# A change to a kernel

A Trainium2 kernel in Tile for eight cores. Each change is traced through the code before it is run; then its result is given, and at the end why.

## The inputs

From the reference program:

~~~python
kernel_name = 'mk_prb_d2_jaxref_r8_f4cc2d'
~~~

The reference program's inputs, by name, type and shape, before any split over the cores:

~~~text
L0_attn_hidden_states: bfloat16 [1, 1024, 512]
L0_attn_q_a_w: bfloat16 [512, 192]
L0_attn_q_a_norm_w: bfloat16 [192]
L0_attn_q_b_w: bfloat16 [192, 6144]
L0_attn_kv_a_w: bfloat16 [512, 128]
L0_attn_kv_a_norm_w: bfloat16 [64]
L0_attn_kv_b_w: bfloat16 [64, 8192]
L0_attn_o_w: bfloat16 [4096, 512]
L0_attn_idx_wq_w: bfloat16 [512, 2048]
L0_attn_idx_wk_w: bfloat16 [512, 128]
L0_attn_idx_weights_w: bfloat16 [512, 16]
L0_ffn_w1: bfloat16 [1376, 512]
L0_ffn_w3: bfloat16 [1376, 512]
L0_ffn_w2: bfloat16 [512, 1376]
L0_ffn_lora_A1: bfloat16 [16, 512]
L0_ffn_lora_B1: bfloat16 [1376, 16]
L0_ffn_lora_A3: bfloat16 [16, 512]
L0_ffn_lora_B3: bfloat16 [1376, 16]
L0_ffn_lora_A2: bfloat16 [16, 1376]
L0_ffn_lora_B2: bfloat16 [512, 16]
L1_attn_Wq: bfloat16 [512, 512]
L1_attn_Wkv: bfloat16 [512, 256]
L1_attn_Wo: bfloat16 [512, 512]
L1_attn_bo: bfloat16 [512]
L1_ffn_inter_w: bfloat16 [512, 2048]
L1_ffn_inter_b: bfloat16 [2048]
L1_ffn_output_w: bfloat16 [2048, 512]
L1_ffn_output_b: bfloat16 [512]
~~~

## The kernel

This version passes the check below. Parts that the changes do not touch are left out, as marked.

~~~python
import ml_dtypes
import numpy as np
import concourse.bass as bass
from concourse import mybir
BF = mybir.dt.bfloat16
F32 = mybir.dt.float32
H16 = mybir.dt.float16
A = mybir.AluOpType
AF = mybir.ActivationFunctionType
AX = mybir.AxisListType
# ... lines 11 to 21 stand in the diff
        "L0_attn_kv_b_w": (None, ALL),
        "L0_attn_o_w": (ALL, None),
        "L0_ffn_w1": (ALL, None),
        "L0_ffn_w3": (ALL, None),
        "L0_ffn_w2": (ALL, None),
        "L0_ffn_lora_B1": (ALL, None),
        "L0_ffn_lora_B3": (ALL, None),
        "L0_ffn_lora_B2": (ALL, None),
    }
def _tables():
    p = np.arange(128)
    bft = np.zeros((8, 128, 1024 + 1024 + 16 + 128), np.float32)
    f32t = np.zeros((8, 128, 128), np.float32)
    inv = 1.0 / 10000.0 ** (np.arange(0, 64, 2, dtype=np.float32) / 64)
    for c in range(8):
        pos = 128 * (p // 16) + 16 * c + p % 16
        k = np.arange(1024)
        bft[c, :, 0:1024] = np.where(k[None, :] <= pos[:, None], 0.0, -1e30)
        bft[c, :, 1024:2048] = np.where(k[None, :] <= pos[:, None], 0.0, 2e30)
        bft[c, :, 2048:2064] = (p[:, None] <= 16 * c + np.arange(16)[None, :]).astype(np.float32)
        ang = pos[:, None].astype(np.float32) * inv[None, :].astype(np.float32)
        cs, sn = np.cos(ang), np.sin(ang)
        tab = np.concatenate([cs, cs, -sn, sn], 1)
        bft[c, :, 2064:2192] = tab
# ... lines 46 to 49 left out
        for q in range(32):
            mg[:, g, q] = (q == 8 * (g % 4) + n8 % 8)
    cb = np.concatenate([np.eye(128, dtype=np.float32), mg.reshape(128, 512)], 1)
    io = np.broadcast_to(np.arange(8, dtype=np.float32), (128, 8)).copy()
    b16 = ml_dtypes.bfloat16
    return bft.astype(b16), f32t, cb.astype(b16), io
def kernel(tc, ins, outs):
    nc = tc.nc
    PE, V, S, G, SY = nc.tensor, nc.vector, nc.scalar, nc.gpsimd, nc.sync
    out = outs[0]
    bft_np, f32t_np, cb_np, io_np = _tables()
    d_bft = nc.inline_tensor(bft_np, name="tab_bf")
    d_f32 = nc.inline_tensor(f32t_np, name="tab_f32")
    d_cb = nc.inline_tensor(cb_np, name="tab_c")
    d_io = nc.inline_tensor(io_np, name="tab_io")
    def I(n):
# ... lines 66 to 74 stand in the diff
            tag = tag or TAGS.get(name)
            if tag:
                kw["tag"] = tag
            if bufs:
                kw["bufs"] = bufs
            return sb.tile(shape, dt, name=name, **kw)
        def psA(name="psa"):
            return pA.tile([128, 512], F32, name=name, tag="a")
        def psS(name="pss"):
            return pS.tile([128, 2, 512], F32, name=name, tag="s")
        def cpy(e, o, i):
            if e is S:
                S.activation(o, i, AF.Copy)
            else:
                e.tensor_copy(o, i)
# ... lines 90 to 94 left out
        S.dma_start(out=cb[:], in_=d_cb[:, :])
        ident = cb[:, 0:128]
        wp = t([128, 4, 448], BF, "wp")
        wiw = t([128, 4, 16], BF, "wiw")
        S.dma_start(out=wp[:, :, 128:256], in_=I("L0_attn_idx_wk_w").rearrange("(k p) n -> p k n", p=128))
        SY.dma_start(out=wp[:, :, 0:128], in_=I("L0_attn_kv_a_w").rearrange("(k p) n -> p k n", p=128))
        S.dma_start(out=wiw[:], in_=I("L0_attn_idx_weights_w").rearrange("(k p) n -> p k n", p=128))
        SY.dma_start(out=wp[:, :, 256:448], in_=I("L0_attn_q_a_w").rearrange("(k p) n -> p k n", p=128))
# ... lines 103 to 110 left out
        kb = t([64, 1024], BF, "kb")
# ... lines 112 to 114 left out
        S.dma_start(out=qb0[:], in_=I("L0_attn_q_b_w")[0:128, :])
        S.dma_start(out=qb1[:], in_=I("L0_attn_q_b_w")[128:192, :])
        S.dma_start(out=kb[:], in_=I("L0_attn_kv_b_w"))
        G.dma_start(out=nq0[:], in_=I("L0_attn_q_a_norm_w")[0:128].unsqueeze(1))
        G.dma_start(out=nq1[:], in_=I("L0_attn_q_a_norm_w")[128:192].unsqueeze(1))
        G.dma_start(out=nkv[:], in_=I("L0_attn_kv_a_norm_w").unsqueeze(1))
        bft = t([128, 2192], BF, "bft")
        SY.dma_start(out=bft[:], in_=d_bft[:, :, :][bass.ds(pid, 1)])
        cbias, pbias = bft[:, 0:1024], bft[:, 1024:2048]
        wo0 = t([128, 4, 512], BF, "wo0")
        SY.dma_start(out=wo0[:], in_=I("L0_attn_o_w").rearrange("(h p) n -> p h n", p=128))
        w13 = t([128, 2, 2, 512], BF, "w13")
        lA = t([16, 2, 512], BF, "lA")
        lB = t([128, 2, 2, 16], BF, "lB")
        for i, n in enumerate(["L0_ffn_w1", "L0_ffn_w3"]):
            SY.dma_start(out=w13[:, i, 0, :], in_=I(n)[0:128, :])
            SY.dma_start(out=w13[0:44, i, 1, :], in_=I(n)[128:172, :])
        for i in range(2):
            SY.dma_start(out=lA[:, i, :], in_=I("L0_ffn_lora_A%d" % (1 + 2 * i)))
            SY.dma_start(out=lB[:, i, 0, :], in_=I("L0_ffn_lora_B%d" % (1 + 2 * i))[0:128, :])
            SY.dma_start(out=lB[0:44, i, 1, :], in_=I("L0_ffn_lora_B%d" % (1 + 2 * i))[128:172, :])
        w2 = t([64, 1376], BF, "w2")
        SY.dma_start(out=w2[:], in_=I("L0_ffn_w2"))
        lA2 = t([16, 1376], BF, "lA2")
        lB2 = t([64, 16], BF, "lB2")
        SY.dma_start(out=lA2[:], in_=I("L0_ffn_lora_A2"))
        SY.dma_start(out=lB2[:], in_=I("L0_ffn_lora_B2"))
# ... lines 142 to 146 left out
        G.memset(ones[:], 1.0)
        cap = t([128, 1], F32, "cap")
        G.memset(cap[:], 3e38)
        G.memset(cap[0:16, :], -1e29)
        dmk = t([128, 32], BF, "dmk")
        G.memset(dmk[:, 0:16], 0.0)
        def allgather(dst, src, stream):
            with tc.collective(replica_groups=RG, shared_outs=[dst], sems=1, stream=stream) as cc:
                (rs,) = cc.sems
                inc = cc.remote_dma_broadcast_einops(dst, src, remote_sem=rs, repeat="R p f -> S p R f")
                cc.wait_inc(rs, inc, acquire=[dst])
# ... lines 158 to 166 left out
        def rms(x, n, tag):
# ... lines 168 to 170 left out
            S.activation(r[:, 1:2], r[:, 0:1], AF.Sqrt, scale=1.0 / n, bias=eps[:])
            V.reciprocal(r[:, 2:3], r[:, 1:2])
            return r[:, 2:3]
        def transpose4(src, dst, e=V):
            ps = psA()
            for k in range(4):
                PE.matmul(ps[:, 128 * k:128 * k + 128], lhsT=src[:, 128 * k:128 * k + 128], rhs=ident, start=True, stop=True)
# ... lines 178 to 181 left out
        xf = t([128, 512], F32, "xf", tag="f4a")
        xn = t([128, 512], H16, "xn")
        xnl = t([128, 512], H16, "xnl", tag="f4b")
        V.tensor_scalar(xf[:], xo[:], mu, rstd, A.subtract, A.mult)
        S.activation(xn[:], xf[:], AF.Copy)
        V.tensor_tensor(xnl[:], xf[:], xn[:], A.subtract)
        xnT = t([128, 4, 128], H16, "xnT")
        xlT = t([128, 4, 128], H16, "xlT", tag="f4c")
        transpose4(xn, xnT, S)
        transpose4(xnl, xlT, V)
        pp = psA("pp")
        for k in range(4):
            PE.matmul(pp[:, 0:448], lhsT=xnT[:, k, :], rhs=wp[:, k, :], start=k == 0, stop=k == 3, skip_group_check=True)
        for k in range(4):
            PE.matmul(pp[:, 128:256], lhsT=xlT[:, k, :], rhs=wp[:, k, 128:256], start=False, stop=k == 3, skip_group_check=True)
# ... lines 197 to 205 left out
        V.tensor_tensor(kt[:, 0], kview, C2, A.mult)
        V.tensor_tensor(kt[:, 1, 0], kview[:, 1], S2[:, 0], A.mult)
        V.tensor_tensor(kt[:, 1, 1], kview[:, 0], S2[:, 1], A.mult)
        V.tensor_tensor(krow[:, 64:128].rearrange("p (two i) -> p two i", two=2), kt[:, 0], kt[:, 1], A.add)
        V.tensor_scalar(krow[:, 0:64], pp[:, 0:64], kr, None, A.mult)
        qr_ = rms(pp[:, 256:448], 192, "q")
        qn = t([128, 192], H16, "qn")
        V.tensor_scalar(qn[:], pp[:, 256:448], qr_, None, A.mult)
        iqT = t([128, 2, 16, 16, 8], H16, "iqT")
        def iq_head(hq):
            ps = psA()
            for hh in range(4):
                h = 4 * hq + hh
                for k in range(4):
                    for i, xx in enumerate((xnT, xlT)):
                        PE.matmul(ps[:, 128 * hh:128 * hh + 128], lhsT=wiq[:, k, 128 * h:128 * h + 128], rhs=xx[:, k, :], start=k + i == 0, stop=k + i == 4)
            return ps
        def iq_evac(hq, ps):
            pv = ps[:].rearrange("p (h g e) -> p g h e", h=4, e=8)
            hs = slice(4 * hq, 4 * hq + 4)
            S.activation(iqT[:, 0, :, hs, :], pv, AF.Copy)
            V.tensor_tensor(iqT[:, 1, :, hs, :], pv, iqT[:, 0, :, hs, :], A.subtract)
        ps = psA()
        PE.matmul(ps[:, 0:128], lhsT=krow[:], rhs=ident, start=True, stop=True)
        for i in range(2):
            PE.matmul(ps[:, 128 + 128 * i:256 + 128 * i], lhsT=ikrow[:, i], rhs=ident, start=True, stop=True)
# ... lines 232 to 234 left out
        allgather(eA[:], mA[:], "A")
        p0 = iq_head(0)
        iq_evac(0, p0)
        ps = psA()
        PE.matmul(ps[:, 0:128], lhsT=qn[:, 0:128], rhs=ident, start=True, stop=True)
        PE.matmul(ps[0:64, 128:256], lhsT=qn[:, 128:192], rhs=ident, start=True, stop=True)
        qlT0 = t([128, 128], H16, "qlT0")
        qlT1 = t([64, 128], H16, "qlT1")
        S.activation(qlT0[:], ps[:, 0:128], AF.Copy)
        S.activation(qlT1[:], ps[0:64, 128:256], AF.Copy)
        V.tensor_scalar(qb0[:], qb0[:], nq0[:], None, A.mult)
        V.tensor_scalar(qb1[:], qb1[:], nq1[:], None, A.mult)
        V.tensor_scalar(kb[:], kb[:], nkv[:], None, A.mult)
        p1 = iq_head(1)
        kbT = t([128, 4, 2, 64], BF, "kbT")
        ps = psA()
        for h in range(4):
            for v in range(2):
                PE.matmul(ps[:, (2 * h + v) * 64:(2 * h + v) * 64 + 64], lhsT=kb[:, h * 256 + v * 128:h * 256 + v * 128 + 128], rhs=ident[0:64, 0:64], start=True, stop=True)
        V.tensor_copy(kbT[:].rearrange("p a b c -> p (a b c)"), ps[:])
        iq_evac(1, p1)
        qbT = t([128, 4, 192], BF, "qbT")
        for hp in range(2):
            ps = psA()
            for hh in range(2):
                h = 2 * hp + hh
                PE.matmul(ps[:, hh * 192:hh * 192 + 128], lhsT=qb0[:, h * 192:h * 192 + 128], rhs=ident, start=True, stop=True)
                PE.matmul(ps[:, hh * 192 + 128:hh * 192 + 192], lhsT=qb1[:, h * 192:h * 192 + 128], rhs=ident[0:64, 0:64], start=True, stop=True)
            S.activation(qbT[:, 2 * hp:2 * hp + 2, :].rearrange("p a b -> p (a b)"), ps[:, 0:384], AF.Copy)
# ... lines 264 to 266 left out
        ps = psA()
        ps2 = psA()
        for h in range(4):
            PE.matmul(ps[:, 64 * h:64 * h + 64], lhsT=qbT[:, h, 0:128], rhs=kbT[:, h, 0, :], start=True, stop=True)
            PE.matmul(ps2[0:64, 64 * h:64 * h + 64], lhsT=qbT[:, h, 128:192], rhs=kbT[:, h, 0, :], start=True, stop=True)
        for src, dst in ((qb0, mq0), (qb1, mq1)):
            sv = src[:].rearrange("p (h c) -> p h c", h=4)[:, :, 128:192].rearrange("p h (i two) -> p h two i", two=2)
            dv = dst[:, 1, :].rearrange("p (h two i) -> p h two i", h=4, two=2)
            for tw in range(2):
                G.tensor_copy(dv[:, :, tw], sv[:, :, tw])
        iq_evac(2, p2)
        S.activation(mq0[:, 0, :], ps[:, 0:256], AF.Copy)
        V.tensor_copy(mq1[:, 0, :], ps2[0:64, 0:256])
        eq0 = t([128, 8, 2, 256], H16, "eq0")
        eq1 = t([64, 8, 2, 256], H16, "eq1")
        allgather(eq0[:].rearrange("p r a b -> p r (a b)"), mq0[:].rearrange("p a b -> p (a b)"), "Q0")
        allgather(eq1[:].rearrange("p r a b -> p r (a b)"), mq1[:].rearrange("p a b -> p (a b)"), "Q1")
        p3 = iq_head(3)
        wie = t([128, 4, 16, 8], BF, "wie")
        G.tensor_copy(wie[:].rearrange("p k n e -> p (k n) e"), wiw[:].rearrange("p k n -> p (k n)").unsqueeze(2).broadcast_to([128, 64, 8]))
        G.tensor_copy(dmk[:, 16:32], bft[:, 2048:2064])
        iq_evac(3, p3)
        ps = psA()
        for k in range(4):
            for i, xx in enumerate((xnT, xlT)):
                PE.matmul(ps[:, 0:128], lhsT=wie[:, k].rearrange("p n e -> p (n e)"), rhs=xx[:, k, :], start=k + i == 0, stop=k + i == 4)
        Wg = t([128, 16, 32], F32, "Wg")
        V.tensor_tensor(
# ... lines 295 to 305 stand in the diff
            lt = [iqT[:, i, g].rearrange("p h e -> p (h e)") for i in range(2)]
            for b in range(2):
                j0, j1 = 4 * b, min(4 * b + 4, m + 1)
                if j1 <= j0:
# ... lines 310 to 338 stand in the diff
        jf = t([128, 1024], F32, "jf")
        sm = t([128, 32], F32, "sm")
        for b in range(2):
            V.tensor_scalar(x[:, 512 * b:512 * b + 512], ix[b][:], 1.0, -3e38, A.mult, A.max, accum_out=sm[:, b:b + 1])
            S.activation(xb[:, 512 * b:512 * b + 512], ix[b][:], AF.Copy)
        def topk():
            V.tensor_tensor_reduce(out=jb[:], in0=xb[:], in1=pbias, scale=1.0, scalar=3e38, op0=A.add, op1=A.min, accum_out=sm[:, 2:3])
            V.tensor_tensor(sm[:, 3:4], sm[:, 0:1], sm[:, 1:2], A.max)
            V.tensor_tensor(sm[:, 4:5], sm[:, 3:4], sm[:, 2:3], A.subtract)
            D = t([128, NI + 1], F32, "Dt")
            for i in range(NI + 1):
                G.tensor_scalar(D[:, i:i + 1], sm[:, 4:5], 2.0 ** -(i + 1), None, A.mult)
            tt = t([128, 1], F32, "tt")
            V.scalar_tensor_tensor(tt[:], sm[:, 4:5], 0.5, sm[:, 2:3], A.mult, A.add)
            for i in range(NI):
                V.tensor_scalar(jb[:], xb[:], tt[:], 0.0, A.is_ge, A.add, accum_out=sm[:, 5:6])
                V.tensor_scalar(sm[:, 6:7], sm[:, 5:6], 127.5, 0.5, A.is_ge, A.subtract)
                V.scalar_tensor_tensor(tt[:], D[:, i:i + 1], sm[:, 6:7], tt[:], A.mult, A.add)
            V.scalar_tensor_tensor(sm[:, 7:8], D[:, NI:NI + 1], 1.05, tt[:], A.mult, A.add)
            V.tensor_scalar(jb[:], xb[:], sm[:, 7:8], 0.0, A.is_ge, A.add, accum_out=sm[:, 8:9])
            V.scalar_tensor_tensor(jf[:], jb[:], -2e30, x[:], A.mult, A.add)
            V.max(sm[:, 16:24], jf[:])
            V.tensor_scalar(sm[:, 9:10], sm[:, 8:9], -1.0, 127.0, A.mult, A.add)
            V.tensor_scalar(sm[:, 9:10], sm[:, 9:10], 7.0, None, A.min)
            V.scalar_tensor_tensor(sm[:, 24:32], io8[:], sm[:, 9:10], sm[:, 16:24], A.is_equal, A.mult, accum_out=sm[:, 10:11])
            V.tensor_scalar(sm[:, 11:12], sm[:, 10:11], cap[:], -1e29, A.min, A.max)
            mask = t([128, 1024], BF, "mask")
            V.tensor_scalar(mask[:], x[:], sm[:, 11:12], None, A.is_ge)
            return mask
        KT = t([128, 8, 128], H16, "KT")
# ... lines 369 to 444 stand in the diff
            for hh in range(4):
                h = 4 * c + hh
                sl = slice(128 * hh, 128 * hh + 128)
                PE.matmul(ps[0:64, sl], lhsT=eq0[:, c, 0, 64 * hh:64 * hh + 64], rhs=qlT0[:], start=True, stop=False, skip_group_check=True)
# ... lines 449 to 486 stand in the diff
            for jj in range(4):
                j = 4 * b + jj
                PE.matmul(ps[:, 128 * jj:128 * jj + 128], lhsT=mask[:, 128 * j:128 * j + 128], rhs=ident, start=True, stop=True)
            cpy(V, maskT[:, 4 * b:4 * b + 4, :].rearrange("p j q -> p (j q)"), ps[:])
# ... lines 491 to 498 stand in the diff
        den = t([128, 2, 64], F32, "den")
        def pv0(hu):
            hg, u = hu // 2, hu % 2
# ... lines 502 to 508 stand in the diff
            h4 = slice(4 * hu, 4 * hu + 4)
            V.reciprocal(den[:, 0, h4], po3[:, :, 64])
            V.tensor_tensor(O0[:, h4, :], po3[:, :, 0:64], den[:, 0, h4].unsqueeze(2).broadcast_to([128, 4, 64]), A.mult)
        def ot0(hg):
            ps = psA()
# ... lines 514 to 554 stand in the diff
            n = min(128, 1376 - 128 * a)
            PE.matmul(y0[:].rearrange("p (r o) -> p r o", r=8), lhsT=gT[0:n, a, :], rhs=ew2[0:n, :, a, :], start=a == 0, stop=False)
        for a in range(16):
            PE.matmul(y0[:], lhsT=OT[:, a, :], rhs=evo[:, a // 2, a % 2, :], start=False, stop=a == 15)
        S.activation(dum[:], eps[:], AF.Sqrt)
        x1 = t([128, 512], F32, "x1")
        V.tensor_tensor(x1[:], y0[:], xo[:], A.add)
        wkv1 = t([128, 4, 256], BF, "wkv1")
        SY.dma_start(out=wkv1[:], in_=I("L1_attn_Wkv").rearrange("(k p) n -> p k n", p=128))
        wq1 = t([128, 4, 512], BF, "wq1")
        SY.dma_start(out=wq1[:], in_=I("L1_attn_Wq").rearrange("(k p) n -> p k n", p=128))
        bi = t([1, 2048], BF, "bi")
        SY.dma_start(out=bi[:], in_=I("L1_ffn_inter_b").unsqueeze(0))
        bo2 = t([1, 2, 512], BF, "bo2")
        SY.dma_start(out=bo2[:, 0, :], in_=I("L1_attn_bo").unsqueeze(0))
        SY.dma_start(out=bo2[:, 1, :], in_=I("L1_ffn_output_b").unsqueeze(0))
# ... lines 571 to 574 left out
        wf2 = t([128, 16, 512], BF, "wf2")
        SY.dma_start(out=wf2[:], in_=I("L1_ffn_output_w").rearrange("(k p) n -> p k n", p=128))
        wqP = t([128, 4, 8, 4, 32], BF, "wqP")
        G.memset(wqP[:].rearrange("p a b c d -> p (a b c d)"), 0.0)
        for k in range(4):
            for a in range(2):
                G.tensor_copy(wqP[:, k, 4 * a:4 * a + 4, :, 0:16],
                              wq1[:, k, 256 * a:256 * a + 256].rearrange("p (g r d) -> p r g d", g=4, r=4))
        mu1, rstd1 = ln_stats(x1[:], "1")
        xn1 = t([128, 512], H16, "xn1")
        V.tensor_scalar(xn1[:], x1[:], mu1, rstd1, A.subtract, A.mult)
        x1T = t([128, 4, 128], H16, "x1T")
        transpose4(xn1, x1T, V)
        ps = psA()
        for a in range(2):
            for k in range(4):
                PE.matmul(ps[:, 128 * a:128 * a + 128], lhsT=wkv1[:, k, 128 * a:128 * a + 128], rhs=x1T[:, k, :], start=k == 0, stop=k == 3)
        mB = t([128, 256], H16, "mB")
        V.tensor_copy(mB[:], ps[:, 0:256])
        eB = t([128, 8, 256], H16, "eB")
        allgather(eB[:], mB[:], "B")
        QT1 = t([128, 8, 128], H16, "QT1")
        for a in range(2):
            ps = psA()
            for r in range(4):
                for k in range(4):
                    PE.matmul(ps[:, 128 * r:128 * r + 128], lhsT=wqP[:, k, 4 * a + r].rearrange("p g d -> p (g d)"), rhs=x1T[:, k, :], start=k == 0, stop=k == 3)
            V.tensor_copy(QT1[:, 4 * a:4 * a + 4, :].rearrange("p a b -> p (a b)"), ps[:])
        V1 = t([128, 8, 8, 17], H16, "V1")
        G.memset(V1[:, :, :, 16:17], 1.0)
        hT = t([128, 16, 128], H16, "hT")
        for c in range(4):
            ps = psA()
            for f in range(4):
                F = 4 * c + f
                sl = slice(128 * f, 128 * f + 128)
                PE.matmul(ps[:, sl], lhsT=bi[:, 128 * F:128 * F + 128], rhs=ones[0:1, :], start=True, stop=False)
                for k in range(4):
                    PE.matmul(ps[:, sl], lhsT=wf1[:, k, 128 * F:128 * F + 128], rhs=x1T[:, k, :], start=False, stop=k == 3)
            S.activation(hT[:, 4 * c:4 * c + 4, :].rearrange("p a b -> p (a b)"), ps[:], AF.Gelu_apprx_tanh)
# ... lines 615 to 636 stand in the diff
                for jj in range(4):
                    PE.matmul(ps[:, 128 * jj:128 * jj + 128], lhsT=KV1[:, a, 4 * b + jj, :], rhs=ident, start=True, stop=True)
# ... lines 639 to 673 stand in the diff
        x2 = t([128, 512], BF, "x2")
        V.tensor_tensor(x2[:], y1[:], x1[:], A.add)
        eO = t([128, 8, 512], BF, "eO")
        allgather(eO[:], x2[:], "O")
        osrc = out[0].rearrange("(m c t) d -> c m t d", m=8, c=8)
        for c in range(8):
            (SY if c % 2 else S).dma_start(out=osrc[c], in_=eO[:, c, :])
~~~

## The check

Each version is built for the chip and then run in the instruction-level simulator with its race detector on. The run must end, and the outputs must be finite and agree with the reference within bounds. A version can fail by a data race, a semaphore race, a deadlock, NaN or inf, wrong values, a read of memory that it has not written, or a refusal by the build. The simulator fills memory that was never written with NaN and refuses most reads of bytes that still belong to an earlier tile. Tile gives a tile its slot at its first write; tiles of one tag take their slots in the order in which the code first writes them, while other ready work may be reordered; a deadlock over slots is found when the kernel is built.

## Change 1, to the kernel above

~~~diff
--- before.py
+++ after.py
@@ -11,11 +11,8 @@
 ALL = ("core_a", "core_b", "hbm")
 RG = [list(range(8))]
 NI = 11
-QB = [0, 0, 0, 0, 64, 64, 96, 96]
-PW = [128 - q for q in QB]
 Q0 = [0, 16, 32, 48, 64, 64, 96, 96]
 CH = [(0,), (1,), (2,), (3,), (4, 5), (6, 7)]
-POFF = [0, 1024, 2048, 3072, 4096, 5120]
 def input_shard_spec():
     return {
         "L0_attn_q_b_w": (None, ALL),
@@ -66,9 +63,9 @@
         return ins[n][tuple(slice(None) for _ in ins[n].shape)]
     with tc.sbuf_pool(name="sb", bufs=1) as sb, tc.psum_pool(name="pS", bufs=2) as pS, tc.psum_pool(name="pA", bufs=4) as pA, tc.manual_schedule():
         TAGS = {"wiq": "big", "evo": "big", "wf2": "big", "ew13": "big2", "wf1": "big2", "eq0": "e8a", "wo1": "e8a", "eq1": "e8b", "wqP": "e8b",
-                "QT": "e8c", "eO": "e8c", "qpe": "f4a", "eB": "f4a", "q1": "f4b", "KV1": "f4b", "q2": "f4c", "V1": "f4c", "iqT": "P3", "hT": "wp",
+                "QT": "e8c", "eO": "e8c", "qpe": "f4a", "eB": "f4a", "q1": "f4b", "KV1": "f4b", "q2": "f4c", "V1": "f4c", "iqT": "P2", "hT": "wp",
                 "w13": "f4e", "OT": "f4e", "mw13": "f3a", "gl": "f3a", "lA2": "f3b", "gT": "f3b", "jf": "f4g", "QT1": "f4g", "ixs": "f4h", "O1T": "f4h", "O1": "w2", "mB": "ikrow", "O0": "f4g",
-                "bi": "wo0", "bo2": "kb", "wkv1": "lA", "bft": "f5", "wq1": "f5", "ixb": "f2a", "x1": "f2a", "jb": "f2b", "mask": "f2b",
+                "sl1": "w2", "mw2": "kb", "bi": "wo0", "bo2": "kb", "wkv1": "lA", "bft": "f5", "wq1": "f5", "ixb": "f2a", "x1": "f2a", "jb": "f2b", "mask": "f2b",
                 "xn": "f1a", "x2": "f1a", "mq0": "f1b", "xn1": "f1b", "mq1": "f1c", "x1T": "f1c"}
         def t(shape, dt, name, tag=None, bufs=None):
             kw = {}
@@ -295,11 +292,60 @@
             Wg[:].rearrange("p (a b) c -> p a b c", a=4),
             ps[:, 0:128].rearrange("p (a c) -> p a c", a=4).unsqueeze(2).broadcast_to([128, 4, 4, 32]),
             cb[:, 128:640].rearrange("p (a b c) -> p a b c", a=4, b=4), A.mult)
+        mvo = t([128, 2, 512], H16, "mvo")
+        for pr in range(2):
+            ps = psA()
+            for hh in range(2):
+                PE.matmul(ps[64 * hh:64 * hh + 64, :], lhsT=kbT[:, 2 * pr + hh, 1, :], rhs=wo0[:, 2 * pr + hh, :], start=True, stop=True, tile_position=(0, 64 * hh))
+            S.activation(mvo[:, pr, :], ps[:], AF.Copy)
+        lBT = t([16, 2, 172], BF, "lBT")
+        lB2T = t([16, 64], BF, "lB2T")
+        ps = psA()
+        for i in range(2):
+            PE.matmul(ps[0:16, 172 * i:172 * i + 128], lhsT=lB[:, i, 0, :], rhs=ident, start=True, stop=True)
+            PE.matmul(ps[0:16, 172 * i + 128:172 * i + 172], lhsT=lB[0:44, i, 1, :], rhs=ident[0:44, 0:44], start=True, stop=True)
+        PE.matmul(ps[0:16, 344:408], lhsT=lB2[:], rhs=ident[0:64, 0:64], start=True, stop=True)
+        S.activation(lBT[:].rearrange("p a b -> p (a b)"), ps[0:16, 0:344], AF.Copy, scale=2.0)
+        S.activation(lB2T[:], ps[0:16, 344:408], AF.Copy, scale=2.0)
+        mw13 = t([128, 2, 4, 172], H16, "mw13")
+        for i in range(2):
+            for kp in range(2):
+                ps = psA()
+                for kk in range(2):
+                    k = 2 * kp + kk
+                    o = 172 * kk
+                    ks = slice(128 * k, 128 * k + 128)
+                    PE.matmul(ps[:, o:o + 172], lhsT=lA[:, i, ks], rhs=lBT[:, i, :], start=True, stop=False, skip_group_check=True)
+                    PE.matmul(ps[:, o:o + 128], lhsT=w13[:, i, 0, ks], rhs=ident, start=False, stop=True, skip_group_check=True)
+                    PE.matmul(ps[:, o + 128:o + 172], lhsT=w13[0:44, i, 1, ks], rhs=ident[0:44, 0:44], start=False, stop=True, skip_group_check=True)
+                S.activation(mw13[:, i, 2 * kp:2 * kp + 2, :].rearrange("p k o -> p (k o)"), ps[:, 0:344], AF.Copy)
+        mw2 = t([128, 11, 64], H16, "mw2")
+        G.memset(mw2[:, 10, :], 0.0)
+        for c, (a0, a1) in enumerate(((0, 8), (8, 11))):
+            ps = psA()
+            for a in range(a0, a1):
+                n = min(128, 1376 - 128 * a)
+                o = ps[0:n, 64 * (a - a0):64 * (a - a0) + 64]
+                PE.matmul(o, lhsT=lA2[:, 128 * a:128 * a + n], rhs=lB2T[:], start=True, stop=False, skip_group_check=True)
+                PE.matmul(o, lhsT=w2[:, 128 * a:128 * a + n], rhs=ident[0:64, 0:64], start=False, stop=True, skip_group_check=True)
+            if c == 0:
+                S.activation(mw2[:, 0:8, :].rearrange("p a b -> p (a b)"), ps[:], AF.Copy)
+            else:
+                S.activation(mw2[:, 8:10, :].rearrange("p a b -> p (a b)"), ps[:, 0:128], AF.Copy)
+                S.activation(mw2[0:96, 10, :], ps[0:96, 128:192], AF.Copy)
+        ew13 = t([128, 8, 2, 4, 172], H16, "ew13")
+        allgather(ew13[:].rearrange("p r a b c -> p r (a b c)"), mw13[:].rearrange("p a b c -> p (a b c)"), "W13")
+        evo = t([128, 8, 2, 512], H16, "evo")
+        allgather(evo[:].rearrange("p r a b -> p r (a b)"), mvo[:].rearrange("p a b -> p (a b)"), "VO")
+        ew2 = t([128, 8, 11, 64], H16, "ew2")
+        allgather(ew2[:].rearrange("p r a b -> p r (a b)"), mw2[:].rearrange("p a b -> p (a b)"), "W2")
         ikv = [eA[:, :, 128 + 128 * i:256 + 128 * i].rearrange("p r (j t) -> p j r t", t=16) for i in range(2)]
         ix = [psA("ix0"), psA("ix1")]
         for b in range(2):
             PE.matmul(ix[b][:], lhsT=ident, rhs=cbias[:, 512 * b:512 * b + 512], start=True, stop=False, skip_group_check=True)
-        def score(g):
+        RB = [t([128, 4, 1024], F32, "RB%d" % i, tag="P%d" % i) for i in range(2)]
+        slot = [0]
+        def score(g, eng):
             m = g // 2
             n = 128 * (m + 1)
             ps = psS()
@@ -310,29 +356,55 @@
                     continue
                 for i, (a_, b_) in enumerate(((0, 0), (0, 1), (1, 0))):
                     PE.matmul(ps[:, b, 0:(j1 - j0) * 128].rearrange("p (j r t) -> p j r t", r=8, t=16), lhsT=lt[a_], rhs=ikv[b_][:, j0:j1], start=i == 0, stop=i == 2)
-            R = t([128, n], F32, "R%d" % g, tag="P%d" % (g % 3))
+            R = RB[(slot[0] // 4) % 2][:, slot[0] % 4, 0:n]
+            slot[0] += 1
             pv = ps[:].rearrange("p a b -> p (a b)")[:, 0:n]
-            if g % 2:
-                S.activation(R[:], pv, AF.Relu)
+            if eng is S:
+                S.activation(R, pv, AF.Relu)
             else:
-                V.tensor_scalar(R[:], pv, 0.0, None, A.max)
+                V.tensor_scalar(R, pv, 0.0, None, A.max)
             return R
-        def wsum(g, R):
-            n = 128 * (g // 2 + 1)
-            gb = g // 4
+        def wsum(batch):
             for b in range(2):
-                nn = min(512, n - 512 * b)
-                if nn <= 0:
-                    continue
-                PE.matmul(ix[b][32 * gb:32 * gb + 32, 0:nn], lhsT=Wg[:, g, :], rhs=R[:, 512 * b:512 * b + nn], start=False, stop=False, tile_position=(0, 32 * gb), skip_group_check=True)
-        Rs = {}
-        order = list(range(15, -1, -1))
-        for i, g in enumerate(order):
-            Rs[g] = score(g)
-            if i >= 2:
-                wsum(order[i - 2], Rs[order[i - 2]])
-        wsum(order[14], Rs[order[14]])
-        wsum(order[15], Rs[order[15]])
+                for g, R in batch:
+                    gb = g // 4
+                    nn = min(512, 128 * (g // 2 + 1) - 512 * b)
+                    if nn <= 0:
+                        continue
+                    PE.matmul(ix[b][32 * gb:32 * gb + 32, 0:nn], lhsT=Wg[:, g, :], rhs=R[:, 512 * b:512 * b + nn], start=False, stop=False, tile_position=(0, 32 * gb), skip_group_check=True)
+        C2b = bft[:, 2064:2128]
+        S2b = bft[:, 2128:2192]
+        qpe = t([128, 32, 64], H16, "qpe")
+        q1 = t([128, 32, 64], H16, "q1")
+        q2 = t([128, 32, 64], H16, "q2")
+        def qpe_mm():
+            for c in range(4):
+                ps = psA()
+                o3 = ps[:].rearrange("p (r b) -> p r b", r=2)
+                PE.matmul(o3, lhsT=qlT0[:], rhs=eq0[:, 2 * c:2 * c + 2, 1, :], start=True, stop=False)
+                PE.matmul(o3, lhsT=qlT1[:], rhs=eq1[:, 2 * c:2 * c + 2, 1, :], start=False, stop=True)
+                S.activation(qpe[:, 8 * c:8 * c + 8, :].rearrange("p h d -> p (h d)"), ps[:], AF.Copy)
+        def rope():
+            for c in range(2):
+                hs = slice(16 * c, 16 * c + 16)
+                V.tensor_tensor(q1[:, hs], qpe[:, hs], C2b.unsqueeze(1).broadcast_to([128, 16, 64]), A.mult)
+                V.tensor_tensor(q2[:, hs, 0:32], qpe[:, hs, 32:64], S2b[:, 0:32].unsqueeze(1).broadcast_to([128, 16, 32]), A.mult)
+                V.tensor_tensor(q2[:, hs, 32:64], qpe[:, hs, 0:32], S2b[:, 32:64].unsqueeze(1).broadcast_to([128, 16, 32]), A.mult)
+                V.tensor_tensor(q1[:, hs], q1[:, hs], q2[:, hs], A.add)
+        batches = [[15, 11, 7, 3], [14, 10, 6, 2], [13, 9, 5, 1], [12, 8, 4, 0]]
+        prev = None
+        for bi_, gs_ in enumerate(batches):
+            cur = []
+            for gi, g in enumerate(gs_):
+                cur.append((g, score(g, (V, S, V, S)[gi] if bi_ % 2 else (S, V, S, V)[gi])))
+                if gi == 1 and prev:
+                    wsum(prev)
+            prev = cur
+            if bi_ == 1:
+                qpe_mm()
+            if bi_ == 2:
+                rope()
+        wsum(prev)
         x = t([128, 1024], F32, "ixs")
         xb = t([128, 1024], BF, "ixb")
         jb = t([128, 1024], BF, "jb")
@@ -369,76 +441,12 @@
         for j in range(8):
             G.tensor_copy(KT[:, j, :].rearrange("p (r t) -> p r t", t=16), eA[:, :, 16 * j:16 * j + 16])
         mask = topk()
-        C2b = bft[:, 2064:2128]
-        S2b = bft[:, 2128:2192]
-        qpe = t([128, 32, 64], H16, "qpe")
-        for c in range(4):
-            ps = psA()
-            o3 = ps[:].rearrange("p (r b) -> p r b", r=2)
-            PE.matmul(o3, lhsT=qlT0[:], rhs=eq0[:, 2 * c:2 * c + 2, 1, :], start=True, stop=False)
-            PE.matmul(o3, lhsT=qlT1[:], rhs=eq1[:, 2 * c:2 * c + 2, 1, :], start=False, stop=True)
-            S.activation(qpe[:, 8 * c:8 * c + 8, :].rearrange("p h d -> p (h d)"), ps[:], AF.Copy)
-        q1 = t([128, 32, 64], H16, "q1")
-        q2 = t([128, 32, 64], H16, "q2")
-        for c in range(4):
-            hs = slice(8 * c, 8 * c + 8)
-            G.tensor_tensor(q1[:, hs], qpe[:, hs], C2b.unsqueeze(1).broadcast_to([128, 8, 64]), A.mult)
-            G.tensor_tensor(q2[:, hs, 0:32], qpe[:, hs, 32:64], S2b[:, 0:32].unsqueeze(1).broadcast_to([128, 8, 32]), A.mult)
-            G.tensor_tensor(q2[:, hs, 32:64], qpe[:, hs, 0:32], S2b[:, 32:64].unsqueeze(1).broadcast_to([128, 8, 32]), A.mult)
-            G.tensor_tensor(q1[:, hs], q1[:, hs], q2[:, hs], A.add)
         Vt = t([128, 8, 65], H16, "Vt")
         ps = psA()
         for j in range(8):
             PE.matmul(ps[:, 64 * j:64 * j + 64], lhsT=KT[0:64, j, :], rhs=ident[0:64, 0:64], start=True, stop=True)
         S.activation(Vt[:, :, 0:64], ps[:].rearrange("p (j c) -> p j c", j=8), AF.Copy)
         G.memset(Vt[:, :, 64:65], 1.0)
-        mvo = t([128, 2, 512], H16, "mvo")
-        for pr in range(2):
-            ps = psA()
-            for hh in range(2):
-                PE.matmul(ps[64 * hh:64 * hh + 64, :], lhsT=kbT[:, 2 * pr + hh, 1, :], rhs=wo0[:, 2 * pr + hh, :], start=True, stop=True, tile_position=(0, 64 * hh))
-            S.activation(mvo[:, pr, :], ps[:], AF.Copy)
-        lBT = t([16, 2, 172], BF, "lBT")
-        lB2T = t([16, 64], BF, "lB2T")
-        ps = psA()
-        for i in range(2):
-            PE.matmul(ps[0:16, 172 * i:172 * i + 128], lhsT=lB[:, i, 0, :], rhs=ident, start=True, stop=True)
-            PE.matmul(ps[0:16, 172 * i + 128:172 * i + 172], lhsT=lB[0:44, i, 1, :], rhs=ident[0:44, 0:44], start=True, stop=True)
-        PE.matmul(ps[0:16, 344:408], lhsT=lB2[:], rhs=ident[0:64, 0:64], start=True, stop=True)
-        S.activation(lBT[:].rearrange("p a b -> p (a b)"), ps[0:16, 0:344], AF.Copy, scale=2.0)
-        S.activation(lB2T[:], ps[0:16, 344:408], AF.Copy, scale=2.0)
-        mw13 = t([128, 2, 4, 172], H16, "mw13")
-        for i in range(2):
-            for kp in range(2):
-                ps = psA()
-                for kk in range(2):
-                    k = 2 * kp + kk
-                    o = 172 * kk
-                    ks = slice(128 * k, 128 * k + 128)
-                    PE.matmul(ps[:, o:o + 172], lhsT=lA[:, i, ks], rhs=lBT[:, i, :], start=True, stop=False, skip_group_check=True)
-                    PE.matmul(ps[:, o:o + 128], lhsT=w13[:, i, 0, ks], rhs=ident, start=False, stop=True, skip_group_check=True)
-                    PE.matmul(ps[:, o + 128:o + 172], lhsT=w13[0:44, i, 1, ks], rhs=ident[0:44, 0:44], start=False, stop=True, skip_group_check=True)
-                S.activation(mw13[:, i, 2 * kp:2 * kp + 2, :].rearrange("p k o -> p (k o)"), ps[:, 0:344], AF.Copy)
-        mw2 = t([128, 11, 64], H16, "mw2")
-        G.memset(mw2[:, 10, :], 0.0)
-        for c, (a0, a1) in enumerate(((0, 8), (8, 11))):
-            ps = psA()
-            for a in range(a0, a1):
-                n = min(128, 1376 - 128 * a)
-                o = ps[0:n, 64 * (a - a0):64 * (a - a0) + 64]
-                PE.matmul(o, lhsT=lA2[:, 128 * a:128 * a + n], rhs=lB2T[:], start=True, stop=False, skip_group_check=True)
-                PE.matmul(o, lhsT=w2[:, 128 * a:128 * a + n], rhs=ident[0:64, 0:64], start=False, stop=True, skip_group_check=True)
-            if c == 0:
-                S.activation(mw2[:, 0:8, :].rearrange("p a b -> p (a b)"), ps[:], AF.Copy)
-            else:
-                S.activation(mw2[:, 8:10, :].rearrange("p a b -> p (a b)"), ps[:, 0:128], AF.Copy)
-                S.activation(mw2[0:96, 10, :], ps[0:96, 128:192], AF.Copy)
-        ew13 = t([128, 8, 2, 4, 172], H16, "ew13")
-        allgather(ew13[:].rearrange("p r a b c -> p r (a b c)"), mw13[:].rearrange("p a b c -> p (a b c)"), "W13")
-        evo = t([128, 8, 2, 512], H16, "evo")
-        allgather(evo[:].rearrange("p r a b -> p r (a b)"), mvo[:].rearrange("p a b -> p (a b)"), "VO")
-        ew2 = t([128, 8, 11, 64], H16, "ew2")
-        allgather(ew2[:].rearrange("p r a b -> p r (a b)"), mw2[:].rearrange("p a b -> p (a b)"), "W2")
         QT = t([128, 32, 128], H16, "QT")
         def qt(c):
             ps = psA()
@@ -449,38 +457,69 @@
                 PE.matmul(ps[0:64, sl], lhsT=eq1[:, c, 0, 64 * hh:64 * hh + 64], rhs=qlT1[:], start=False, stop=True, skip_group_check=True)
                 PE.matmul(ps[64:128, sl], lhsT=q1[:, h, :], rhs=ident, start=True, stop=True, skip_group_check=True)
             S.activation(QT[:, 4 * c:4 * c + 4, :].rearrange("p h q -> p (h q)"), ps[:], AF.Copy)
-        PH = []
-        for hg in range(4):
-            Ph = t([128, 5632], BF, "Ph%d" % hg, tag="P%d" % hg)
-            for j in range(1, 4):
-                G.memset(Ph[:, POFF[j]:POFF[j] + 1024].rearrange("p (h q) -> p h q", q=128)[:, :, 0:16 * j], 0.0)
-            PH.append(Ph)
-        def pview(hg, j):
-            ci = min(j, 4 + (j - 4) // 2)
-            n = 4 * PW[j]
-            k = len(CH[ci])
-            return PH[hg][:, POFF[ci]:POFF[ci] + 2 * k * n].rearrange("p (u k h q) -> p u k h q", u=2, k=k, q=PW[j])[:, :, CH[ci].index(j)]
-        def expall(hg, ci, ps, scale):
+        PT3 = [t([128, 8, 2, 4, 128], BF, "PT%d" % i, tag="P%d" % i) for i in range(3)]
+        for i in (2, 0, 1):
+            for j in range(1, 8):
+                G.memset(PT3[i][:, j, :, :, 0:16 * j].rearrange("p u h q -> p (u h) q"), 0.0)
+        PH = [PT3[2], PT3[0], PT3[1], PT3[2]]
+        def spack(ps, js):
+            if len(js) == 1:
+                w = 128 - Q0[js[0]]
+                return [[ps[:, u, 0:4 * w].rearrange("p (h q) -> p h q", h=4) for u in range(2)]]
+            w = 128 - Q0[js[0]]
+            fl = ps[:].rearrange("p a b -> p (a b)")
+            return [[fl[:, (8 * ji + 4 * u) * w:(8 * ji + 4 * u + 4) * w].rearrange("p (h q) -> p h q", h=4) for u in range(2)] for ji in range(2)]
+        def expall(P, ci, ps, scale):
             js = CH[ci]
-            if ci < 4:
-                j = js[0]
-                S.activation(pview(hg, j)[:, :, :, 16 * j:128], ps[:, :, 0:4 * (128 - 16 * j)].rearrange("p u (h q) -> p u h q", h=4), AF.Exp, scale=scale)
+            w = 128 - Q0[js[0]]
+            if len(js) == 1:
+                S.activation(P[:, js[0], :, :, Q0[js[0]]:128], ps[:, :, 0:4 * w].rearrange("p u (h q) -> p u h q", h=4), AF.Exp, scale=scale)
             else:
-                n = 8 * PW[js[0]]
-                S.activation(PH[hg][:, POFF[ci]:POFF[ci] + 2 * n].rearrange("p (u x) -> p u x", u=2), ps[:, :, 0:n], AF.Exp, scale=scale)
-        for hg in range(4):
-            qt(2 * hg)
-            qt(2 * hg + 1)
-            for ci, js in enumerate(CH):
-                ps = psS()
-                off = 0
-                for j in js:
-                    w = 128 - Q0[j]
-                    for u in range(2):
-                        h0 = 8 * hg + 4 * u
-                        PE.matmul(ps[:, u, off:off + 4 * w].rearrange("p (h q) -> p h q", h=4), lhsT=KT[:, j, :], rhs=QT[:, h0:h0 + 4, Q0[j]:128], start=True, stop=True)
-                    off += 4 * w
-                expall(hg, ci, ps, 192.0 ** -0.5)
+                S.activation(P[:, js[0]:js[0] + 2, :, :, Q0[js[0]]:128].rearrange("p j u h q -> p (j u h) q"),
+                             ps[:].rearrange("p a b -> p (a b)")[:, 0:16 * w].rearrange("p (x q) -> p x q", q=w), AF.Exp, scale=scale)
+        def s0(hg, ci):
+            ps = psS()
+            pk = spack(ps, CH[ci])
+            for ji, j in enumerate(CH[ci]):
+                for u in range(2):
+                    h0 = 8 * hg + 4 * u
+                    PE.matmul(pk[ji][u], lhsT=KT[:, j, :], rhs=QT[:, h0:h0 + 4, Q0[j]:128], start=True, stop=True)
+            expall(PH[hg], ci, ps, 192.0 ** -0.5)
+        gl = t([128, 1376], H16, "gl")
+        def ffn0(c):
+            p1 = psA("p1")
+            p3 = psA("p3")
+            for i, p_ in enumerate((p1, p3)):
+                for k in range(4):
+                    PE.matmul(p_[:, 0:344].rearrange("p (r o) -> p r o", r=2), lhsT=xnT[:, k, :], rhs=ew13[:, 2 * c:2 * c + 2, i, k, :], start=k == 0, stop=k == 3)
+            cs = slice(344 * c, 344 * c + 344)
+            sl1 = t([128, 2, 344], F32, "sl1_%d" % c, tag="w2")
+            S.activation(sl1[:, 0], p1[:, 0:344], AF.Silu)
+            S.activation(sl1[:, 1], p3[:, 0:344], AF.Copy)
+            G.tensor_tensor(gl[:, cs], sl1[:, 0], sl1[:, 1], A.mult)
+        gT = t([128, 11, 128], H16, "gT")
+        def gtr(c):
+            a0, a1 = ((0, 4), (4, 8), (8, 11))[c]
+            ps = psA()
+            for a in range(a0, a1):
+                n = min(128, 1376 - 128 * a)
+                PE.matmul(ps[0:n, 128 * (a - a0):128 * (a - a0) + 128], lhsT=gl[:, 128 * a:128 * a + n], rhs=ident, start=True, stop=True)
+            if c < 2:
+                S.activation(gT[:, a0:a1, :].rearrange("p a b -> p (a b)"), ps[:], AF.Copy)
+            else:
+                S.activation(gT[:, 8:10, :].rearrange("p a b -> p (a b)"), ps[:, 0:256], AF.Copy)
+                S.activation(gT[0:96, 10, :], ps[0:96, 256:384], AF.Copy)
+        for c in range(4):
+            qt(c)
+            ffn0(c)
+        for c in range(3):
+            gtr(c)
+        for hg in range(3):
+            if hg:
+                qt(2 * hg + 2)
+                qt(2 * hg + 3)
+            for ci in range(6):
+                s0(hg, ci)
         maskT = t([128, 8, 128], BF, "maskT")
         for b in range(2):
             ps = psA()
@@ -491,8 +530,9 @@
         def maskmul(hg):
             for j in range(8):
                 e = G if j in (3, 6, 7) else V
-                pv = pview(hg, j)[:, :, :, Q0[j] - QB[j]:]
-                mv_ = maskT[:, j, Q0[j]:128].unsqueeze(1).unsqueeze(1).broadcast_to([128, 2, 4, 128 - Q0[j]])
+                pv = PH[hg][:, j, :, :, Q0[j]:128]
+                q_ = Q0[j]
+                mv_ = maskT[:, j, q_:128].unsqueeze(1).unsqueeze(1).broadcast_to([128, 2, 4, 128 - q_])
                 e.tensor_tensor(pv, pv, mv_, A.mult)
         O0 = t([128, 32, 64], H16, "O0")
         OT = t([128, 16, 128], H16, "OT")
@@ -502,7 +542,7 @@
             po = psA("po")
             for hh in range(4):
                 for j in range(8):
-                    PE.matmul(po[QB[j]:128, 65 * hh:65 * hh + 65], lhsT=pview(hg, j)[:, u, hh], rhs=Vt[:, j, :], start=j == 0, stop=j == 7, tile_position=(0, QB[j]), skip_group_check=True)
+                    PE.matmul(po[:, 65 * hh:65 * hh + 65], lhsT=PH[hg][:, j, u, hh], rhs=Vt[:, j, :], start=j == 0, stop=j == 7, skip_group_check=True)
             return po
         def norm0(hu, po):
             po3 = po[:, 0:260].rearrange("p (h c) -> p h c", h=4)
@@ -514,41 +554,19 @@
             for a in range(4):
                 PE.matmul(ps[:, 128 * a:128 * a + 128], lhsT=O0[:, 8 * hg + 2 * a:8 * hg + 2 * a + 2, :].rearrange("p h c -> p (h c)"), rhs=ident, start=True, stop=True)
             S.activation(OT[:, 4 * hg:4 * hg + 4, :].rearrange("p a q -> p (a q)"), ps[:], AF.Copy)
-        gl = t([128, 1376], H16, "gl")
-        def ffn0(c):
-            p1 = psA("p1")
-            p3 = psA("p3")
-            for i, p_ in enumerate((p1, p3)):
-                for k in range(4):
-                    PE.matmul(p_[:, 0:344].rearrange("p (r o) -> p r o", r=2), lhsT=xnT[:, k, :], rhs=ew13[:, 2 * c:2 * c + 2, i, k, :], start=k == 0, stop=k == 3)
-            cs = slice(344 * c, 344 * c + 344)
-            sl1 = t([128, 344], F32, "sl1_%d" % c, tag="sl1", bufs=2)
-            S.activation(sl1[:], p1[:, 0:344], AF.Silu)
-            V.tensor_tensor(gl[:, cs], p3[:, 0:344], sl1[:], A.mult)
-        gT = t([128, 11, 128], H16, "gT")
-        def gtr(c):
-            a0, a1 = ((0, 4), (4, 8), (8, 11))[c]
-            ps = psA()
-            for a in range(a0, a1):
-                n = min(128, 1376 - 128 * a)
-                PE.matmul(ps[0:n, 128 * (a - a0):128 * (a - a0) + 128], lhsT=gl[:, 128 * a:128 * a + n], rhs=ident, start=True, stop=True)
-            if c < 2:
-                S.activation(gT[:, a0:a1, :].rearrange("p a b -> p (a b)"), ps[:], AF.Copy)
-            else:
-                S.activation(gT[:, 8:10, :].rearrange("p a b -> p (a b)"), ps[:, 0:256], AF.Copy)
-                S.activation(gT[0:96, 10, :], ps[0:96, 256:384], AF.Copy)
         maskmul(0)
-        for c in range(4):
-            ffn0(c)
         for hg in range(4):
             pa = pv0(2 * hg)
-            pb = pv0(2 * hg + 1)
-            if hg < 3:
+            if hg < 2:
                 maskmul(hg + 1)
             norm0(2 * hg, pa)
+            pb = pv0(2 * hg + 1)
             norm0(2 * hg + 1, pb)
-            if hg < 3:
-                gtr(hg)
+            if hg == 0:
+                for ci in range(6):
+                    s0(3, ci)
+            if hg == 1:
+                maskmul(3)
             ot0(hg)
         y0 = psA("y0")
         for a in range(11):
@@ -615,22 +633,21 @@
         KV1 = t([128, 2, 8, 128], H16, "KV1")
         for a in range(2):
             V.tensor_copy(KV1[:, a].rearrange("p j (r t) -> p j r t", t=16), eB[:, :, 128 * a:128 * a + 128].rearrange("p r (j t) -> p j r t", t=16))
-        def s1(a, pr):
-            for ci, js in enumerate(CH):
-                ps = psS()
-                off = 0
-                for j in js:
-                    w = 128 - Q0[j]
-                    for u in range(2):
-                        g = 2 * pr + u
-                        gs = slice(32 * g, 32 * g + 16)
-                        PE.matmul(ps[:, u, off:off + 4 * w].rearrange("p (h q) -> p h q", h=4), lhsT=KV1[gs, a, j, :], rhs=QT1[gs, 4 * a:4 * a + 4, Q0[j]:128], start=True, stop=True, tile_position=(32 * g, 0))
-                    off += 4 * w
-                expall(2 * a + pr, ci, ps, 0.25)
-                for j in js:
-                    lo, hi = Q0[j] - QB[j], 16 * j + 16 - QB[j]
-                    pv = pview(2 * a + pr, j)[:, :, :, lo:hi]
-                    V.tensor_tensor(pv, pv, dmk[:, 32 - (hi - lo):32].unsqueeze(1).unsqueeze(1).broadcast_to([128, 2, 4, hi - lo]), A.mult)
+        U = [PT3[0], PT3[1], PT3[2], PT3[0]]
+        def s1(i, ci):
+            a, pr = i // 2, i % 2
+            ps = psS()
+            pk = spack(ps, CH[ci])
+            for ji, j in enumerate(CH[ci]):
+                for u in range(2):
+                    g = 2 * pr + u
+                    gs = slice(32 * g, 32 * g + 16)
+                    PE.matmul(pk[ji][u], lhsT=KV1[gs, a, j, :], rhs=QT1[gs, 4 * a:4 * a + 4, Q0[j]:128], start=True, stop=True, tile_position=(32 * g, 0))
+            expall(U[i], ci, ps, 0.25)
+            for j in CH[ci]:
+                pv = U[i][:, j, :, :, Q0[j]:16 * j + 16]
+                w = 16 * j + 16 - Q0[j]
+                V.tensor_tensor(pv, pv, dmk[:, 32 - w:32].unsqueeze(1).unsqueeze(1).broadcast_to([128, 2, 4, w]), A.mult)
         def v1(a):
             for b in range(2):
                 ps = psA()
@@ -639,35 +656,39 @@
                 V.tensor_copy(V1[:, 4 * b:4 * b + 4, 4 * a:4 * a + 4, 0:16], ps[:].rearrange("p (j g d) -> p j g d", j=4, g=4)[:, :, :, 16:32])
         O1 = t([128, 512], H16, "O1")
         O1T = t([128, 4, 128], H16, "O1T")
-        def pv1(a, pr, po):
-            for h8 in range(8):
+        def pv1(i, h8s):
+            a, pr = i // 2, i % 2
+            for h8 in h8s:
                 hh = 8 * pr + h8
                 for j in range(8):
-                    PE.matmul(po[QB[j]:128, 17 * hh:17 * hh + 17], lhsT=pview(2 * a + pr, j)[:, h8 // 4, h8 % 4], rhs=V1[:, j, 4 * a + hh // 4, :], start=j == 0, stop=j == 7, tile_position=(0, QB[j]), skip_group_check=True)
+                    PE.matmul(pos[a][:, 17 * hh:17 * hh + 17], lhsT=U[i][:, j, h8 // 4, h8 % 4], rhs=V1[:, j, 4 * a + hh // 4, :], start=j == 0, stop=j == 7, skip_group_check=True)
         def norm1(a, po):
             po3 = po[:, 0:272].rearrange("p (h c) -> p h c", h=16)
             h16 = slice(16 * a, 16 * a + 16)
             V.reciprocal(den[:, 1, h16], po3[:, :, 16])
             V.tensor_tensor(O1[:, 256 * a:256 * a + 256].rearrange("p (h c) -> p h c", h=16), po3[:, :, 0:16], den[:, 1, h16].unsqueeze(2).broadcast_to([128, 16, 16]), A.mult)
-        s1(0, 0)
+        for ci in range(6):
+            s1(0, ci)
         v1(0)
-        s1(0, 1)
-        v1(1)
         y1 = psA("y1")
         for i in range(2):
             PE.matmul(y1[:], lhsT=ones[0:1, :], rhs=bo2[:, i, :], start=i == 0, stop=False)
-        for f in range(16):
-            PE.matmul(y1[:], lhsT=hT[:, f, :], rhs=wf2[:, f, :], start=False, stop=False)
-        poa = psA("poa")
-        pob = psA("pob")
-        pv1(0, 0, poa)
-        s1(1, 0)
-        pv1(0, 1, poa)
-        norm1(0, poa)
-        s1(1, 1)
-        pv1(1, 0, pob)
-        pv1(1, 1, pob)
-        norm1(1, pob)
+        for ci in range(6):
+            s1(1, ci)
+            for f in range(16 * ci // 6, 16 * (ci + 1) // 6):
+                PE.matmul(y1[:], lhsT=hT[:, f, :], rhs=wf2[:, f, :], start=False, stop=False)
+        v1(1)
+        pos = [psA("poa"), psA("pob")]
+        for ci in range(6):
+            s1(2, ci)
+            pv1(0, range(8 * ci // 6, 8 * (ci + 1) // 6))
+        for ci in range(6):
+            s1(3, ci)
+            pv1(1, range(8 * ci // 6, 8 * (ci + 1) // 6))
+        norm1(0, pos[0])
+        pv1(2, range(8))
+        pv1(3, range(8))
+        norm1(1, pos[1])
         transpose4(O1, O1T)
         for r in range(4):
             PE.matmul(y1[:], lhsT=O1T[:, r, :], rhs=wo1[:, r, :], start=False, stop=r == 3)
~~~

### Trace

1. The hunks in order, without judgement.
- Constants: `QB`, `PW`, `POFF` removed; `Q0` and `CH` kept.
- TAGS: iqT moves from `P3` to `P2`; `sl1` joins `w2`; `mw2` joins `kb`.
- The weight block (mvo, lBT, mw13, mw2 and three allgathers) moves before scoring.
- `RB0`/`RB1` [128,4,1024] F32 on P0/P1 replace the R tiles; `wsum` takes batches; `qpe_mm` and `rope` run inside scoring, rope on V.
- `PT0..2` [128,8,2,4,128] BF replace four Ph tiles; `spack` gives a new PSUM layout for score tiles.
- `ffn0`/`gtr` move before `s0`; the gate product moves to G through SBUF.
- pv0/pv1 take full 128-row outputs; s0(3) runs inside the pv loop.
- Layer 1: `U`, `s1(i, ci)` on the new layout, with interleaved pv1.

2. Space and tags. P slots before: four of 5632·2 = 11264 B, 45056 B. After: three of 8·2·4·128·2 = 16384 B, 49152 B. That adds 4096 B. Removed: the `sl1` pair, 2·344·4 = 2752 B, and mw2's own 11·64·2 = 1408 B. The net is −64 B. w2 is 1376·2 = 2752 B and sl1 is 2·344·4 = 2752 B, so that tag keeps its size. mw2 (1408 B) fits under kb (2048 B). SBUF does not grow.

3. Slot order: can a tag wait on a later tile? P2: iqT is last read by `score` in batch 3; PT2 is first written by G.memset after `wsum(prev)`. P0/P1: RB's last readers are the wsum of batches 2 and 3, before the PT0/PT1 memsets. kb: its last read is in the kbT matmuls, then mw2, then bo2. w2: w2 is last read building mw2, then sl1_0..3, then O1. big: wiq's last read is `iq_head(3)`, before the moved VO gather. f4b/f4c: the last uses of xnl and xlT precede q1/q2. f4g goes jf, O0, QT1. Each earlier tile's last reader precedes the next tile's first writer, so no cycle appears.

4. PSUM slots. pS holds 2·2 banks and pA 4, eight in all. During scoring ix0 and ix1 are live and `qpe_mm` rotates over the two free pA slots. At the end y1, poa, pob and the transpose tile make four. `v1(1)` uses pA while only y1 is held. Slots come from a free pool, so both fit.

5. RB reuse. Batch 0 fills RB0 slots 0–3 and batch 1 fills RB1. `wsum(prev)` for batch 0 comes at gi = 1 of batch 1. Batch 2 refills RB0 afterwards; batch 3 refills RB1 after batch 1's sum, issued in batch 2. The final `wsum(prev)` takes batch 3. All 16 g occur once. For g = 15, n = 1024; for g = 0, n = 128 and b = 1 gives nn < 0, skipped. No unwritten column is read. In wsum, neighbouring matmuls have gb = 3,2,1,0: different column tiles on disjoint partitions of one bank, which the Trainium skill's PSUM page allows.

6. Engine legality of the moved arithmetic. `G.tensor_tensor(gl[:, cs], sl1[:, 0], sl1[:, 1], A.mult)` reads only SBUF; both halves are written by S from p1 and p3. rope is on V over SBUF. No GpSimd operand is in PSUM. Closed.

7. Are the cut columns of PT zero? The memset covers q 0:16j for j = 1..7. The exp writes `Q0[js[0]]:128`. For j = 5, 0:64 stays zero and 64:80 is overwritten; maskmul multiplies 64:128 by maskT, which is zero there. In layer 1, j = 5 has w = 96−64 = 32 and uses `dmk[:, 0:32]`, sixteen zeros then the triangle; j = 4 has w = 16 and uses `dmk[:, 16:32]`. j = 7 also has w = 32. Reuse never writes below Q0, so the zeros survive, and full-row pv matmuls read defined data.

8. PT reuse. PH[3] and PH[0] share PT2. `s0(3, ci)` is written after pv0(0) and pv0(1), and maskmul(3) at hg = 1 precedes pv0(6). In layer 1, U[3] is PT0: pv1(0) over ranges 0,1,2–3,4,5,6–7 finishes h8 = 0..7 before the s1(3) loop. Both v1 calls precede pv1. Closed.

9. The packed layout, values first. For CH (4,5), w = 64: offsets (8·ji+4·u)·64 are 0, 256, 512, 768, each 256 long. For (6,7), w = 32: 0, 128, 256, 384. No matmul crosses 512 columns. expall reads 16·w columns as (j u h) groups of w, the same order as the PT slice. The values are right.

10. The packed layout, banks. Before, s1 wrote `ps[:, u, off:off + 4 * w]`, so u chose the bank. Now, for a two-j chunk, bank and u are separate:
- (4,5): ji = 0 puts u = 0 at 0:256 and u = 1 at 256:512, both in bank 0; ji = 1 puts both in bank 1.
- (6,7): all four are in bank 0.
For s0 this is harmless, because `lhsT=KT[:, j, :]` uses all 128 rows and the matmuls follow each other through the whole array.

11. Question: in s1, do neighbouring matmuls use different row tiles? `gs = slice(32 * g, 32 * g + 16)` with `g = 2 * pr + u` and `tile_position=(32 * g, 0)`. For i = 0, ci = 4, j = 4: u = 0 runs at row tile 0 into bank 0, columns 0:256; u = 1 at row tile 32 into bank 0, columns 256:512, back to back. For pr = 1 the row tiles are 64 and 96. Both outputs span all 128 partitions, so they share every bank × quadrant. For ci = 0..3, `ps[:, u, 0:4 * w]` still separates them.

12. Does anything order the two? The TensorE page says matmuls in distinct row groups run concurrently, starting about 4 ns apart; in-order completion does not keep writes from overlapping in time. The PSUM page states that different row tiles may not access one bank at the same time, that software must synchronise them, and that such a pair raises PSUM_COLLISION even at disjoint columns. Tile gives two TensorE instructions queue order only, which is not enough across row tiles. Between the u = 0 and u = 1 matmuls there is no instruction or wait; expall follows all of them. The suspicion stands: ci = 4 and ci = 5 of every s1 call conflict.

13. Remaining places. `mvo` uses column tiles. qt mixes K = 128 with K = 64 at row 0, whose rows overlap, so those are not disjoint row tiles. pv1 completes all j of one hh before the next start, so no open group is cleared. The collective's inner lines are partly left out, but dst and src tiles are written before each call and streams keep their distinct names.

14. Weighing. Space, slots, zero columns and values all close. One fault remains and holds on every schedule: in layer 1 the packed pair chunks let row tiles 32·g of u = 0 and u = 1 write one PSUM bank concurrently. The forecast is a PSUM bank conflict reported as a data race, first met at `s1(0, 4)`. The remaining doubt is whether the detector models row-tile concurrency.

Verdict before the run: it fails with a data race (chance of passing: 14 in 100).

### Result

The version failed with a data race.

~~~text
concourse.bass_interp.WorkerRaceCondition: Worker process crashed during simulation: 2 (exit code 1), 3 (exit code 1), 4 (exit code 1), 5 (exit code 1), 6 (exit code 1), 7 (exit code 1), 8 (exit code 1)
Worker 2 raised bass_rust.PsumBankConflict: PSUM bank conflict (core 1): PE WRITE(pss_1731) and the earlier PE WRITE(pss_1731) both use PSUM bank 0, partitions 0-31, and nothing orders them: the earlier instruction is PE instruction #1962 and engine PE is only synchronized with PE instructions through #1956. PSUM collision: two Tensor Engine matmuls from different row tiles (stationary operands at SBUF partitions 0 and 32, tiling mode 32x128) write the same PSUM bank quadrant (partitions 0-127 and 0-127) without ordering. The PE array runs different row tiles of one tiling mode concurrently; o [cut]
Prior Instruction I-1732 :  PE Matmult wait:S[Activation_88]>=100 out=[dt.float32@pss_1731_set:[[1024, 128], [1, 256]]] in=[dt.float16@QT1_1578_set+64:[[1024, 16], [128, 4], [1, 64]], dt.float16@KV1_1706_set+512:[[2048, 16], [1, 128]]] start_tensor_calc=True stop_tensor_calc=True tile_size=(32, 128) tile_position=(0, 0) ldweights=False  layer=timed_kernel
Current Instruction I-1733 :  PE Matmult out=[dt.float32@pss_1731_set+256:[[1024, 128], [1, 256]]] in=[dt.float16@QT1_1578_set+32832:[[1024, 16], [128, 4], [1, 64]], dt.float16@KV1_1706_set+66048:[[2048, 16], [1, 128]]] start_tensor_calc=True stop_tensor_calc=True tile_size=(32, 128) tile_position=(32, 0) ldweights=False  layer=timed_kernel
Prior Instruction Traceback:
File "kernel.py", line 671, in kernel
s1(0, ci)
File "kernel.py", line 645, in s1
PE.matmul(pk[ji][u], lhsT=KV1[gs, a, j, :], rhs=QT1[gs, 4 * a:4 * a + 4, Q0[j]:128], start=True, stop=True, tile_position=(32 * g, 0))
~~~

## Trying a fix

Steps 10 to 12 found it. The message's two pss_1731 writes, I-1732 and I-1733, are `s1(0, 4)`, j = 4: u = 0 at tile_position (0, 0), columns 0 to 255, and u = 1 at (32, 0) from +256, both in bank 0. `spack` must let u choose the bank again, and `expall` must follow.

~~~diff
--- before.py
+++ after.py
@@ -464,18 +464,11 @@
         PH = [PT3[2], PT3[0], PT3[1], PT3[2]]
         def spack(ps, js):
-            if len(js) == 1:
-                w = 128 - Q0[js[0]]
-                return [[ps[:, u, 0:4 * w].rearrange("p (h q) -> p h q", h=4) for u in range(2)]]
             w = 128 - Q0[js[0]]
-            fl = ps[:].rearrange("p a b -> p (a b)")
-            return [[fl[:, (8 * ji + 4 * u) * w:(8 * ji + 4 * u + 4) * w].rearrange("p (h q) -> p h q", h=4) for u in range(2)] for ji in range(2)]
+            return [[ps[:, u, 4 * ji * w:4 * (ji + 1) * w].rearrange("p (h q) -> p h q", h=4) for u in range(2)] for ji in range(len(js))]
         def expall(P, ci, ps, scale):
             js = CH[ci]
             w = 128 - Q0[js[0]]
-            if len(js) == 1:
-                S.activation(P[:, js[0], :, :, Q0[js[0]]:128], ps[:, :, 0:4 * w].rearrange("p u (h q) -> p u h q", h=4), AF.Exp, scale=scale)
-            else:
-                S.activation(P[:, js[0]:js[0] + 2, :, :, Q0[js[0]]:128].rearrange("p j u h q -> p (j u h) q"),
-                             ps[:].rearrange("p a b -> p (a b)")[:, 0:16 * w].rearrange("p (x q) -> p x q", q=w), AF.Exp, scale=scale)
+            for ji, j in enumerate(js):
+                S.activation(P[:, j, :, :, Q0[j]:128], ps[:, :, 4 * ji * w:4 * (ji + 1) * w].rearrange("p u (h q) -> p u h q", h=4), AF.Exp, scale=scale)
         def s0(hg, ci):
             ps = psS()
~~~

Each u now keeps one bank: its two pair blocks end at column 512 for w = 64 and 256 for w = 32, and share one row tile. Both `s0` and `s1` use the helper, so writers and `expall` agree. Each pair takes two activations of the form already used for one j; no tile grows. The new risk is an indexing slip. The later layer 1 interleaving and the final values remain unseen, which leaves some doubt. Chance of passing: 84 in 100.

The patched version passed the check.

The run confirms that the check's only reported fault is gone and the values agree; the patched version was not run on a chip. The patch cures the fault: each u, and so each row tile, writes its own bank. It gives up the single activation over a pair chunk, which is now two, and the flat packing. The `s0` matmuls had no row-tile conflict; they change because they share the helpers.

## Why change 1 failed

The deciding rule is on the Trainium skill's PSUM page: different row tiles may not write one bank at the same time, and software must order them. Before the change `ps[:, u, off:off + 4 * w]` protected these lines, since u chose the bank.

By the page's per-bank rule a chip would be harmed too: for two row tiles in one bank and quadrant it measured error 1004 at 4 or more columns per matmul, and these write 256 or 128.

The trace in hindsight. The forecast was right, for the real cause. Steps 10 to 12 decided it.

Step 12 overstates its source in "raises PSUM_COLLISION even at disjoint columns". The PSUM page's disjoint-column runs pair two different engines. For two row tiles it gives error 1004 at 4 or more columns and silently wrong sums at 1 or 2, without saying whether the columns were disjoint. The finding still holds, since the page's rule is per bank.

Recounted, the −64 B of step 2, the offsets of steps 9 and 10 and the ranges of step 8 hold. Step 13 calls the collective's inner lines partly left out; `allgather` is printed down to its `cc.wait_inc`, and the remark has no weight on the verdict. The same step is wrong that dst tiles are written before each call: `ew13`, `evo` and `ew2` are only made there, and the collective itself fills them. Only the src tiles are written before, so this does not touch the verdict either.

The failing run settles step 14's doubt: the detector models row-tile concurrency. The patched version passed, so the check found no second fault behind the first.

To carry over. When a change repacks the PSUM output of matmuls that run at different row tile positions, work out the bank of each output for every chunk shape. Unordered matmuls from different row tiles of one tiling mode that write the same partition quadrant need different banks, even where their columns are disjoint.
